# A change to a kernel

A Trainium2 kernel in raw Bass. Each change is traced through the code before it is run; then its result is given, and at the end why.

## The inputs

From the reference program:

~~~python
kernel_name = 'mk_seq_preln_d1_jaxref_r8_f879c2'
~~~

The reference program's inputs, by name, type and shape:

~~~text
L0_attn_x: float32 [8, 512, 128]
L0_attn_w_qkv: float32 [384, 128]
L0_attn_w_proj: float32 [128, 128]
L0_attn_q_norm_w: float32 [8]
L0_attn_k_norm_w: float32 [8]
L0_ffn_signatures_raw: float32 [64, 128]
L0_ffn_knot_values: float32 [8]
L0_ffn_temperature: float32 [1]
L0_ffn_compress_w1: float32 [128, 32]
L0_ffn_compress_b1: float32 [32]
L0_ffn_compress_w2: float32 [32, 2]
L0_ffn_compress_b2: float32 [2]
L0_ffn_spline_w1: float32 [64, 2, 16]
L0_ffn_spline_b1: float32 [64, 16]
L0_ffn_spline_w2: float32 [64, 16, 1]
L0_ffn_spline_b2: float32 [64, 1]
L0_ffn_directions: float32 [64, 128]
L0_ffn_norm_gamma: float32 [128]
L0_ffn_norm_beta: float32 [128]
L0_ffn_output_scale: float32 [1]
~~~

## The kernel

This version passes the check below. Parts that the changes do not touch are left out, as marked.

~~~python
from contextlib import ExitStack
import numpy as np
import concourse.bass as bass
from concourse import mybir
F32 = mybir.dt.float32
BF16 = mybir.dt.bfloat16
ALU = mybir.AluOpType
ACT = mybir.ActivationFunctionType
AX = mybir.AxisListType
P = 128
B, T, D = 8, 512, 128
H, HD = 16, 8
TT = T // P
NT = B * TT
NQ = H // 4
NP = 3
ROWS = 6 * HD
Q_PARTS = (0, 0, 0, 1, 1, 2)
K_PARTS = (0, 1, 2, 0, 1, 0)
SLOTS = 5
SW = 1024
VW = 32
NTILE, TPC, NCL = 64, 8, 8
GRID, COMP, KNOTS = 16, 32, 8
NSC = NCL + NTILE + COMP
TABW = 4 * GRID + 1 + D
EPS_LN, EPS_RMS = 1e-5, 1e-6
SCALE = HD ** -0.5
THETA = 32.0
BIG = 3.0e38
G = 16
C_ID = 0
C_MIN = C_ID + P
C_COS = C_MIN + P
C_SIN = C_COS + TT * HD
C_STEP = C_SIN + TT * HD
C_J = C_STEP + KNOTS
C_PREF = C_J + KNOTS
C_EPS = C_PREF + 8
NCONST = C_EPS + 2
V_QW = 0
V_KW = V_QW + HD
V_KNOT = V_KW + HD
V_TEMP = V_KNOT + KNOTS
# ... lines 45 to 47 left out
V_GAM = V_B2 + 2
V_BET = V_GAM + D
V_OS = V_BET + D
NVEC = V_OS + 1
def unit_of(kb, c):
    hh, gg = c // 2, c % 2
    if kb == 0:
        return 3 * gg, 512 * hh
    if kb == 2:
        return 2, 512 * hh + 256 * gg
    return 3 * gg + 1, 512 * hh + (384 if kb == 3 else 0)
def build(nc, x_d, wqkv_d, wproj_d, sig_d, cw1_d, tab_d, vec_d, const_d, out_d):
    with ExitStack() as ctx:
        def sb(name, shape, dt=F32):
            return ctx.enter_context(nc.sbuf_tensor(name, shape, dt))
        def psum(name, shape):
            return ctx.enter_context(nc.psum_tensor(name, shape, F32))
        def sem(name):
            return ctx.enter_context(nc.semaphore(name))
# ... lines 67 to 70 left out
        const = sb("const", [P, NCONST])
        vec = sb("vec", [P, NVEC])
# ... lines 73 to 86 left out
        xnT = sb("xnT", [P, T])
# ... lines 88 to 94 left out
        rest = sb("rest", [P, 2, T])
        stq = sb("stq", [P, NQ, 2, T], BF16)
        stk = sb("stk", [P, NQ, 2, T], BF16)
        vaug = sb("vaug", [P, TT, H, VW])
        pt = sb("pt", [P, 2, SLOTS * SW])
        oT = sb("oT", [P, 2, T])
        rec = sb("rec", [P, TT, 4])
        on = sb("on", [P, TT, D])
        onT = sb("onT", [P, T])
        st6b = sb("st6b", [P, TT, 6])
        mvb = sb("mvb", [P, TT, 2])
        lnrb = sb("lnrb", [P, 6, TT])
        xf1 = sb("xf1", [P, TT, D])
        xfT = sb("xfT", [P, T])
        gap = sb("gap", [P, 1])
        nrt = sb("nrt", [P, 2])
        dk = sb("dk", [P, KNOTS - 1])
        top = sb("top", [P, NT])
        comp = sb("comp", [P, 2, NT])
        mag = sb("mag", [P, NT])
        st6c = sb("st6c", [P, NT, 6])
        mvc = sb("mvc", [P, NT, 2])
        lnrc = sb("lnrc", [P, 6, NT])
        psS = psum("psS", [P, 2, SW])
        psO = psum("psO", [P, 2, 512])
        psA = psum("psA", [P, 512])
        psC = psum("psC", [P, 512])
        scratch = nc.dram_tensor("stacks", [B, 2, H, 6, HD, T], BF16, kind="Internal").ap()
        (const_in, w_in, x0_in, x1_in, xr_in, out_done, scr_done,
         wsc_ready, rope_ready, zeros_ready,
         stat1, mv1, ln1, r01, nw1, xn_ready, t1_done, xnT_done, z_done, z_copied, sq_done,
         ss_done, lnq, rq0, nwq, rq_done, zn_done, rope_a, rope_b, qkr_done,
         kt_done, p1_done, rest_done, p2_done, parts_done,
         s_ready, exp_done, mask_done, v_ready, pv_done, o_copied, ot_done, rec_done, on_done,
         op_done, onT_done, pr_done, x1_done,
         stat2, mv2, ln2, r02, nw2, xf1_ready, xf_stored, xt_done, xfT_done, sc_done, sc_copied,
         prep_dve, tail_dve, tail_pool, ex_done, u7_ready, line_ready, sel_ready, hot_ready, hot_done,
         hotT_ready, got_done, got_copied, hid_ready, gelu_done, prod_ready, cpre_ready, tanh_done,
         stat3, mv3, ln3, r03, nw3, yn_ready, ygb_ready, out_ready) = [sem(n) for n in (
            "const_in w_in x0_in x1_in xr_in out_done scr_done "
            "wsc_ready rope_ready zeros_ready "
            "stat1 mv1 ln1 r01 nw1 xn_ready t1_done xnT_done z_done z_copied sq_done "
            "ss_done lnq rq0 nwq rq_done zn_done rope_a rope_b qkr_done "
            "kt_done p1_done rest_done p2_done parts_done "
            "s_ready exp_done mask_done v_ready pv_done o_copied ot_done rec_done on_done "
            "op_done onT_done pr_done x1_done "
            "stat2 mv2 ln2 r02 nw2 xf1_ready xf_stored xt_done xfT_done sc_done sc_copied "
            "prep_dve tail_dve tail_pool ex_done u7_ready line_ready sel_ready hot_ready hot_done "
            "hotT_ready got_done got_copied hid_ready gelu_done prod_ready cpre_ready tanh_done "
            "stat3 mv3 ln3 r03 nw3 yn_ready ygb_ready out_ready").split()]
        stack_in = [sem(f"stack_in{j}") for j in range(NQ)]
        NG = NT * NCL
        ptf = pt[:, :, :].rearrange("p a n -> p (a n)")
        got = ptf[:, 0:NT * TABW].rearrange("p (t n) -> p t n", n=TABW)
        step = ptf[:, 0:NG * KNOTS].rearrange("p (g k) -> p g k", k=KNOTS)
        cell = ptf[:, 2048:2048 + NG * (KNOTS - 1)].rearrange("p (g k) -> p g k", k=KNOTS - 1)
        line = ptf[:, 4096:4096 + NG * (KNOTS - 1)].rearrange("p (g k) -> p g k", k=KNOTS - 1)
# ... lines 152 to 162 left out
        xff = xf[:, :, :, :].rearrange("p b t d -> p (b t) d")
        ident = const[:, C_ID:C_ID + P]
        eps_ln = const[:, C_EPS:C_EPS + 1]
        eps_rms = const[:, C_EPS + 1:C_EPS + 2]
        block = ctx.enter_context(nc.Block())
        def over_batches(eng, body):
            body(0)
            with eng.Fori(1, B - 3) as b:
                body(b)
            for b in range(B - 3, B + 1):
                body(b)
        def place(b):
            return b if isinstance(b, int) else 1
        def later(i, n):
            return i >= n if isinstance(i, int) else True
        @block.sync
        def _(sp):
            sp.dma_start(const[:, :], const_d).then_inc(const_in, 16)
            sp.dma_start(xs[:, 0], x_d[0].rearrange("(t p) d -> p t d", p=P)).then_inc(x0_in, 16)
            sp.dma_start(vec[:, :], vec_d.broadcast_to([P, NVEC])).then_inc(w_in, 16)
            sp.dma_start(wqkv[:, :], wqkv_d).then_inc(w_in, 16)
            sp.dma_start(xs[:, 1], x_d[1].rearrange("(t p) d -> p t d", p=P)).then_inc(x1_in, 16)
            sp.dma_start(sig[:, :], sig_d).then_inc(w_in, 16)
            sp.dma_start(wproj[:, :], wproj_d).then_inc(w_in, 16)
            sp.dma_start(wsc[:, NCL + NTILE:NSC], cw1_d).then_inc(w_in, 16)
            sp.dma_start(tab[:, :], tab_d).then_inc(w_in, 16)
            for i in range(2, B):
                sp.dma_start(xs[:, i], x_d[i].rearrange("(t p) d -> p t d", p=P)).then_inc(xr_in, 16)
            def store_parts(i):
                sp.wait_ge(parts_done, (i + 1) * 2)
                for r in range(6):
                    sp.dma_start(scratch[i, 0, :, r], parts[:, 0, Q_PARTS[r], :]).then_inc(scr_done, 16)
                    sp.dma_start(scratch[i, 1, :, r], parts[:, 1, K_PARTS[r], :]).then_inc(scr_done, 16)
            def load_stack(i, j):
                if later(i, 1):
                    sp.wait_ge(s_ready, (i - 1) * (NQ * SLOTS) + (j + 1) * SLOTS)
                for qk, st in ((0, stq), (1, stk)):
                    for hh in range(2):
                        h = 4 * j + 2 * hh
                        sp.dma_start(st[64 * hh:64 * hh + ROWS, j],
                                     scratch[i, qk, h:h + 2].rearrange("g r d t -> (r d) g t"))\
                          .then_inc(stack_in[j], 16)
            store_parts(0)
            sp.wait_ge(scr_done, 12 * 16)
            for j in range(NQ):
                load_stack(0, j)
            store_parts(1)
            def body(b):
                k = place(b)
                if k < B - 1:
                    sp.wait_ge(scr_done, (b + 2) * (12 * 16))
                    for j in range(NQ):
                        load_stack(b + 1, j)
                if k < B - 2:
                    store_parts(b + 2)
            over_batches(sp, body)
            for k in range(NT // G):
                sp.wait_ge(out_ready, k + 1)
                nb = G // TT
                for i in range(k * nb, (k + 1) * nb):
                    sp.dma_start(out_d[i].rearrange("(t p) d -> p t d", p=P), xs[:, i]).then_inc(out_done, 16)
            sp.wait_ge(out_done, B * 16)
        @block.tensor
        def _(pe):
            def transposes(dst, srcs):
                for t, s in enumerate(srcs):
                    ins = nc.tensor.transpose(dst[:, t * P:(t + 1) * P], s, ident)
                return ins
            def norm_transposed(i):
                pe.wait_ge(xn_ready, i + 1)
                if later(i, 2):
                    pe.wait_ge(rest_done, 2 * i - 2)
                elif i == 1:
                    pe.wait_ge(z_copied, TT)
                transposes(psA, [xn[:, t, :] for t in range(TT)]).then_inc(t1_done, 1)
            def project(i, t):
                if t == 0:
                    pe.wait_ge(xnT_done, i + 1)
                else:
                    pe.wait_ge(z_copied, i * TT + t)
                nc.tensor.matmul(psA[:, 0:3 * D], xnT[:, t * P:(t + 1) * P], wqkv[:, :],
                                 start=True, stop=True).then_inc(z_done, 1)
            def qk_transposed(i, qk):
                if qk == 0:
                    pe.wait_ge(qkr_done, i + 1)
                    nxt = min(i + 2, B) if isinstance(i, int) else i + 2
                    pe.wait_ge(z_copied, nxt * TT)
                else:
                    pe.wait_ge(rest_done, 2 * i + 1)
                transposes(psA, [qkr[:, t, qk, :] for t in range(TT)]).then_inc(kt_done, 1)
            def scores(b, j, s):
                g = b * (NQ * SLOTS) + (j * SLOTS + s)
                if s == 0:
                    pe.wait_ge(stack_in[j], (b + 1) * 64)
                if later(g, 2):
                    pe.wait_ge(exp_done, g - 1)
                for c in (0, 2, 1, 3):
                    hh, gg = c // 2, c % 2
                    for kb in range(TT):
                        u, off = unit_of(kb, c)
                        if u != s:
                            continue
                        ins = nc.tensor.matmul(
                            psS[:, (j * SLOTS + s) % 2, off:off + T - kb * P],
                            stk[64 * hh:64 * hh + ROWS, j, gg, kb * P:(kb + 1) * P],
                            stq[64 * hh:64 * hh + ROWS, j, gg, kb * P:T], start=True, stop=True)
                ins.then_inc(s_ready, 1)
            def attend(b, j, kb):
                n = b * NQ + j
                if kb == 0:
                    pe.wait_ge(mask_done, n * SLOTS + SLOTS)
                    pe.wait_ge(v_ready, n + 1)
                    if later(n, 2):
                        pe.wait_ge(o_copied, n - 1)
                for c in range(4):
                    u, off = unit_of(kb, c)
                    ins = nc.tensor.matmul(psO[32 * c:32 * c + VW, j % 2, kb * P:T],
                                           vaug[:, kb, 4 * j + c, :],
                                           pt[:, j % 2, u * SW + off:u * SW + off + T - kb * P],
                                           start=(kb == 0), stop=(kb == TT - 1))
                if kb == TT - 1:
                    ins.then_inc(pv_done, 1)
            def quad_transposed(b, j, free, value):
                n = b * NQ + j
                pe.wait_ge(o_copied, n + 1)
                if free is not None:
                    pe.wait_ge(free, value)
                transposes(psC, [oT[:, j % 2, t * P:(t + 1) * P] for t in range(TT)]).then_inc(ot_done, 1)
            def heads_transposed(i):
                pe.wait_ge(on_done, (i + 1) * NQ)
                transposes(psC, [on[:, t, :] for t in range(TT)]).then_inc(op_done, 1)
            def output_projection(i):
                pe.wait_ge(onT_done, i + 1)
                for t in range(TT):
                    ins = nc.tensor.matmul(psC[:, t * D:(t + 1) * D], onT[:, t * P:(t + 1) * P], wproj[:, :],
                                           start=True, stop=True)
                ins.then_inc(pr_done, 1)
            def router_transposed(i, free, value):
                pe.wait_ge(xf1_ready, i + 1)
                pe.wait_ge(free, value)
                transposes(psC, [xf1[:, t, :] for t in range(TT)]).then_inc(xt_done, 1)
            def router_scores(i):
                pe.wait_ge(xfT_done, i + 1)
                for t in range(TT):
                    ins = nc.tensor.matmul(psC[:, t * NSC:(t + 1) * NSC], xfT[:, t * P:(t + 1) * P], wsc[:, :],
                                           start=True, stop=True)
                ins.then_inc(sc_done, 1)
            def body(b):
                k = place(b)
                for s in range(NQ * SLOTS):
                    j = s // SLOTS
                    jj = (j + 1) % NQ
                    if j < NQ - 1 and k < B:
                        scores(b, jj, s % SLOTS)
                    elif j == NQ - 1 and k < B - 1:
                        scores(b + 1, jj, s % SLOTS)
                    if s % SLOTS > 0 and k < B:
                        attend(b, j, s % SLOTS - 1)
                    if k < B - 3:
                        if s == 3:
                            norm_transposed(b + 3)
                        if s in (5, 7, 9, 11):
                            project(b + 3, (s - 5) // 2)
                    if k < B - 2:
                        if s == 13:
                            qk_transposed(b + 2, 0)
                        if s == 15:
                            qk_transposed(b + 2, 1)
                    if s == 1 and k >= 1:
                        quad_transposed(b - 1, 3, on_done, b * NQ - 1)
                    if s == 3 and k >= 1:
                        heads_transposed(b - 1)
                    if s == 5 and k >= 1:
                        output_projection(b - 1)
                    if s == 6 and k < B:
                        quad_transposed(b, 0, x1_done if k >= 1 else None, b)
                    if s == 11 and k < B:
                        quad_transposed(b, 1, on_done, b * NQ + 1)
                    if s == 13 and k >= 1:
                        if k < B:
                            router_transposed(b - 1, on_done, b * NQ + 2)
                        else:
                            router_transposed(b - 1, x1_done, b)
                    if s == 15 and k >= 1:
                        router_scores(b - 1)
                    if s == 17 and k < B:
                        if k >= 1:
                            quad_transposed(b, 2, sc_copied, b)
                        else:
                            quad_transposed(b, 2, on_done, b * NQ + 2)
            pe.wait_ge(const_in, 16)
            pe.wait_ge(w_in, 6 * 16)
            for i in range(3):
                norm_transposed(i)
                for t in range(TT):
                    project(i, t)
                if i >= 1:
                    qk_transposed(i - 1, 0)
                    qk_transposed(i - 1, 1)
            pe.wait_ge(wsc_ready, 1)
            pe.wait_ge(zeros_ready, 2)
            for s in range(SLOTS):
                scores(0, 0, s)
            over_batches(pe, body)
            pe.wait_ge(hot_ready, 1)
            for q in range(NT // 4):
                if q >= 2:
                    pe.wait_ge(hotT_ready, q - 1)
                bank = (psA, psC)[q % 2]
                for t in range(4):
                    ins = nc.tensor.transpose(bank[0:NTILE, t * P:(t + 1) * P], hot[:, 4 * q + t, :], ident)
                ins.then_inc(hot_done, 1)
            for q in range(NT // 2):
                pe.wait_ge(hotT_ready, q // 2 + 1)
                if q >= 4:
                    pe.wait_ge(got_copied, q - 3)
                for t in range(2):
                    ins = nc.tensor.matmul(psS[:, (q % 4) // 2, (q % 2) * 512 + t * 256:(q % 2) * 512 + t * 256 + TABW],
                                           hotT[:, (2 * q + t) * P:(2 * q + t + 1) * P], tab[:, :],
                                           start=True, stop=True)
                ins.then_inc(got_done, 1)
        @block.scalar
        def _(act):
            nc.scalar.preload_act_table_set("natural_log_exp_and_others")
            def rsqrt_start(out, tmp, in_, scale, eps, log_sem, done_sem, i):
                nc.scalar.activation(tmp, in_, ACT.Ln, bias=eps, scale=scale).then_inc(log_sem, 1)
                act.wait_ge(log_sem, i + 1)
                nc.scalar.activation(out, tmp, ACT.Exp, scale=-0.5).then_inc(done_sem, 1)
            def norm1(i):
                act.wait_ge(mv1, i + 1)
                rsqrt_start(lnr[:, 1, :], lnr[:, 0, :], mv[:, :, 1], 1.0, eps_ln, ln1, r01, i)
            def norm2(i):
                act.wait_ge(mv2, i + 1)
                rsqrt_start(lnrb[:, 1, :], lnrb[:, 0, :], mvb[:, :, 1], 1.0, eps_ln, ln2, r02, i)
            def norm_heads(i):
                act.wait_ge(ss_done, i + 1)
                rsqrt_start(rr[:, 1, :], rr[:, 5, :], rr[:, 0, :], 1.0 / HD, eps_rms, lnq, rq0, i)
            def copy_projected(i, t):
                act.wait_ge(z_done, i * TT + (t + 1))
                if t == 0 and later(i, 1):
                    act.wait_ge(zn_done, i)
                nc.scalar.activation(zqk[:, t, :], psA[:, 0:2 * D], ACT.Copy)
                nc.scalar.activation(vtok[:, i, t, :], psA[:, 2 * D:3 * D], ACT.Copy).then_inc(z_copied, 1)
            def exponentials(b, j, s):
                g = b * (NQ * SLOTS) + (j * SLOTS + s)
                act.wait_ge(s_ready, g + 1)
                if s == 0 and later(b * NQ + j, 2):
                    act.wait_ge(pv_done, b * NQ + (j - 1))
                nc.scalar.activation(pt[:, j % 2, s * SW:(s + 1) * SW], psS[:, (j * SLOTS + s) % 2, :],
                                     ACT.Exp).then_inc(exp_done, 1)
            def body(b):
                k = place(b)
                for s in range(NQ * SLOTS):
                    j = s // SLOTS
                    jj = (j + 1) % NQ
                    if j < NQ - 1 and k < B:
                        exponentials(b, jj, s % SLOTS)
                    elif j == NQ - 1 and k < B - 1:
                        exponentials(b + 1, jj, s % SLOTS)
                    if k < B - 3:
                        if s == 1:
                            norm1(b + 3)
                        if s in (5, 7, 9, 11):
                            copy_projected(b + 3, (s - 5) // 2)
                        if s == 15:
                            norm_heads(b + 3)
                    if k >= 1:
                        if s == 4:
                            act.wait_ge(op_done, b)
                            nc.scalar.activation(onT[:, :], psC[:, :], ACT.Copy).then_inc(onT_done, 1)
                        if s == 8:
                            norm2(b - 1)
                        if s == 14:
                            act.wait_ge(xt_done, b)
                            nc.scalar.activation(xfT[:, :], psC[:, :], ACT.Copy).then_inc(xfT_done, 1)
            act.wait_ge(const_in, 16)
            for i in range(3):
                norm1(i)
                for t in range(TT):
                    copy_projected(i, t)
                norm_heads(i)
            for s in range(SLOTS):
                exponentials(0, 0, s)
            over_batches(act, body)
            act.wait_ge(sc_copied, B)
            nc.scalar.activation(ex.rearrange("p (t c) -> p t c", c=NCL), sc[:, :, 0:NCL], ACT.Exp,
                                 scale=nrt[:, 0:1]).then_inc(ex_done, 1)
            act.wait_ge(sel_ready, 1)
            nc.scalar.activation(ex, sel, ACT.Exp, scale=nrt[:, 0:1]).then_inc(ex_done, 1)
            act.wait_ge(hid_ready, 1)
            nc.scalar.activation(hid, hid, ACT.Gelu).then_inc(gelu_done, 1)
            for q in range(NT // 4):
                act.wait_ge(hot_done, q + 1)
                nc.scalar.activation(hotT[:, q * 4 * P:(q + 1) * 4 * P], (psA, psC)[q % 2][0:NTILE, :], ACT.Copy)\
                  .then_inc(hotT_ready, 1)
            act.wait_ge(cpre_ready, 1)
            nc.scalar.activation(comp[:, :, :], comp[:, :, :], ACT.Tanh).then_inc(tanh_done, 1)
            for q in range(NT // 2):
                act.wait_ge(got_done, q + 1)
                src = psS[:, (q % 4) // 2, (q % 2) * 512:(q % 2) * 512 + 512].rearrange("p (t n) -> p t n", t=2)
                nc.scalar.activation(got[:, 2 * q:2 * q + 2, :], src[:, :, 0:TABW], ACT.Copy).then_inc(got_copied, 1)
            for k in range(NT // G):
                act.wait_ge(mv3, k + 1)
                c = slice(k * G, (k + 1) * G)
                rsqrt_start(lnrc[:, 1, c], lnrc[:, 0, c], mvc[:, c, 1], 1.0, eps_ln, ln3, r03, k)
        @block.vector
        def _(dve):
            ncv = nc.vector
            def prepare():
# ... lines 472 to 474 left out
                def link(ins):
                    n[0] += 1
                    ins.then_inc(prep_dve, 1)
                    dve.wait_ge(prep_dve, n[0])
                ncv.tensor_scalar(sg[:, 0], sig[:, :], 0.3, None, ALU.is_gt)
                link(ncv.tensor_scalar(sg[:, 1], sig[:, :], -0.3, None, ALU.is_lt))
                link(ncv.tensor_tensor(sg[:, 2], sg[:, 0], sg[:, 1], ALU.subtract))
                link(ncv.tensor_tensor(sg[:, 0], sg[:, 2], sig[:, :], ALU.subtract))
                link(ncv.tensor_tensor(wsc[:, NCL:NCL + NTILE], sig[:, :], sg[:, 0], ALU.add))
                tiles = wsc[:, NCL:NCL + NTILE].rearrange("p (c t) -> p t c", t=TPC)
                link(ncv.tensor_tensor(csum[:, 0], tiles[:, 0], tiles[:, 1], ALU.add))
                for t in range(2, TPC):
                    link(ncv.tensor_tensor(csum[:, 0], csum[:, 0], tiles[:, t], ALU.add))
                ncv.tensor_scalar(csum[:, 1], csum[:, 0], 0.0, None, ALU.is_gt)
                link(ncv.tensor_scalar(sg[:, 0, 0:NCL], csum[:, 0], 0.0, None, ALU.is_lt))
                ncv.tensor_tensor(wsc[:, 0:NCL], csum[:, 1], sg[:, 0, 0:NCL], ALU.subtract).then_inc(wsc_ready, 1)
                link(ncv.tensor_scalar(nrt[:, 0:1], vec[:, V_TEMP:V_TEMP + 1], 1e-6, None, ALU.add))
                link(ncv.reciprocal(nrt[:, 1:2], nrt[:, 0:1]))
                ncv.tensor_scalar(nrt[:, 0:1], nrt[:, 1:2], -1.0, None, ALU.mult)
                ncv.tensor_tensor(dk[:, :], vec[:, V_KNOT + 1:V_KNOT + KNOTS], vec[:, V_KNOT:V_KNOT + KNOTS - 1],
                                  ALU.subtract)
                ncv.tensor_scalar(wsq[:, 0], vec[:, V_QW:V_QW + HD], SCALE, None, ALU.mult)
                link(ncv.tensor_copy(wsq[:, 1], vec[:, V_KW:V_KW + HD]))
                cos = const[:, C_COS:C_COS + TT * HD].rearrange("p (t d) -> p t d", t=TT)
                sin = const[:, C_SIN:C_SIN + TT * HD].rearrange("p (t d) -> p t d", t=TT)
                half = HD // 2
                for qk in range(2):
                    w = wsq[:, qk, :].unsqueeze(1)
                    ncv.tensor_tensor(cwt[:, :, qk, :], cos, w.broadcast_to([P, TT, HD]), ALU.mult)
                    ncv.tensor_tensor(swt[:, :, qk, 0:half], sin[:, :, 0:half],
                                      w[:, :, half:HD].broadcast_to([P, TT, half]), ALU.mult)
# ... lines 506 to 508 left out
            def carry():
                ncv.memset(gap[:, :], 0.0)
            def stats(src, st, m, stat_sem, mv_sem, i):
                for t in range(TT):
                    ins = ncv.bn_stats(st[:, t, :], src[:, t, :])
                ins.then_inc(stat_sem, 1)
                dve.wait_ge(stat_sem, i + 1)
                carry()
                for t in range(TT):
                    ins = ncv.bn_aggr(m[:, t, :], st[:, t, :])
                ins.then_inc(mv_sem, 1)
            def refine(v_in, scale, eps, r, buf, nw, i):
                ncv.tensor_scalar(buf[:, 2, :], v_in, scale, eps, ALU.mult, ALU.add)
                ncv.tensor_tensor(buf[:, 3, :], r, r, ALU.mult).then_inc(nw, 1)
                dve.wait_ge(nw, 3 * i + 1)
                ncv.scalar_tensor_tensor(buf[:, 2, :], buf[:, 2, :], -0.5, buf[:, 3, :], ALU.mult, ALU.mult)\
                   .then_inc(nw, 1)
                dve.wait_ge(nw, 3 * i + 2)
                return ncv.scalar_tensor_tensor(buf[:, 4, :], buf[:, 2, :], 1.5, r, ALU.add, ALU.mult)\
                    .then_inc(nw, 1)
            def norm1_stats(i):
                if isinstance(i, int) and i < 2:
                    dve.wait_ge((x0_in, x1_in)[i], 16)
                else:
                    dve.wait_ge(xr_in, 16 * (B - 2))
                stats(xs[:, i], st6, mv, stat1, mv1, i)
            def norm1(i):
                dve.wait_ge(r01, i + 1)
                refine(mv[:, :, 1], 1.0, EPS_LN, lnr[:, 1, :], lnr, nw1, i)
                dve.wait_ge(nw1, 3 * i + 3)
                if later(i, 1):
                    dve.wait_ge(t1_done, i)
                for t in range(TT):
                    ins = ncv.tensor_scalar(xn[:, t, :], xs[:, i, t, :], mv[:, t, 0:1], lnr[:, 4, t:t + 1],
                                            ALU.subtract, ALU.mult)
                ins.then_inc(xn_ready, 1)
            def copy_norm(i):
                dve.wait_ge(t1_done, i + 1)
                if later(i, 1):
                    dve.wait_ge(z_done, i * TT)
                ncv.tensor_copy(xnT[:, :], psA[:, :]).then_inc(xnT_done, 1)
            def head_sums(i):
                dve.wait_ge(sq_done, i + 1)
                if later(i, 1):
                    dve.wait_ge(nwq, 3 * i)
                ncv.tensor_reduce(rr[:, 0, :], sq[:, :, :].rearrange("p t (g d) -> p (t g) d", d=HD),
                                  axis=AX.X, op=ALU.add).then_inc(ss_done, 1)
            def head_norm(i):
                dve.wait_ge(rq0, i + 1)
                if later(i, 1):
                    dve.wait_ge(zn_done, i)
                refine(rr[:, 0, :], 1.0 / HD, EPS_RMS, rr[:, 1, :], rr, nwq, i)
            def split(i, qk):
                dve.wait_ge(kt_done, 2 * i + (qk + 1))
                if qk == 0 and later(i, 1):
                    dve.wait_ge(scr_done, 12 * 16 * i)
                    dve.wait_ge(parts_done, 2 * i)
                ncv.tensor_copy(parts[:, qk, 0, :], psA[:, :]).then_inc(p1_done, 1)
                dve.wait_ge(p1_done, 2 * i + (qk + 1))
                ncv.tensor_tensor(rest[:, qk, :], psA[:, :], parts[:, qk, 0, :], ALU.subtract).then_inc(rest_done, 1)
                dve.wait_ge(rest_done, 2 * i + (qk + 1))
                ncv.tensor_copy(parts[:, qk, 1, :], rest[:, qk, :]).then_inc(p2_done, 1)
            def causal(b, j, s):
                g = b * (NQ * SLOTS) + (j * SLOTS + s)
                dve.wait_ge(exp_done, g + 1)
                w = pt[:, j % 2, s * SW:(s + 1) * SW]
                lim = const[:, C_MIN:C_MIN + P]
                if s == 2:
                    v = w.rearrange("p (a q) -> p a q", a=4)[:, :, 0:P]
                    m = lim.unsqueeze(1).broadcast_to([P, 4, P])
                    ncv.tensor_tensor(v, v, m, ALU.min).then_inc(mask_done, 1)
                    return
                v = w.rearrange("p (a q) -> p a q", a=2)
                m = lim.unsqueeze(1).broadcast_to([P, 2, P])
                ins = ncv.tensor_tensor(v[:, :, 0:P], v[:, :, 0:P], m, ALU.min)
                if s % 3 == 1:
                    ins = ncv.tensor_tensor(v[:, :, 384:512], v[:, :, 384:512], m, ALU.min)
                ins.then_inc(mask_done, 1)
            def copy_quad(b, j):
                n = b * NQ + j
                dve.wait_ge(pv_done, n + 1)
                if later(n, 2):
                    dve.wait_ge(ot_done, n - 1)
                ncv.tensor_copy(oT[:, j % 2, :], psO[:, j % 2, :]).then_inc(o_copied, 1)
# ... lines 593 to 603 left out
            def residual(i):
                dve.wait_ge(pr_done, i + 1)
                ncv.tensor_tensor(xs[:, i], psC[:, :].rearrange("p (t d) -> p t d", t=TT), xs[:, i], ALU.add)\
                   .then_inc(x1_done, 1)
                dve.wait_ge(x1_done, i + 1)
                carry()
                stats(xs[:, i], st6b, mvb, stat2, mv2, i)
            def norm2(i):
                dve.wait_ge(r02, i + 1)
                refine(mvb[:, :, 1], 1.0, EPS_LN, lnrb[:, 1, :], lnrb, nw2, i)
                dve.wait_ge(nw2, 3 * i + 3)
                if later(i, 1):
                    dve.wait_ge(xt_done, i)
                    dve.wait_ge(xf_stored, i)
                for t in range(TT):
                    ins = ncv.tensor_scalar(xf1[:, t, :], xs[:, i, t, :], mvb[:, t, 0:1], lnrb[:, 4, t:t + 1],
                                            ALU.subtract, ALU.mult)
                ins.then_inc(xf1_ready, 1)
            def copy_scores(i):
                dve.wait_ge(sc_done, i + 1)
                ncv.tensor_copy(sc4[:, i], psC[:, 0:TT * NSC]).then_inc(sc_copied, 1)
            sc4 = sc[:, :, :].rearrange("p (b t) n -> p b (t n)", b=B)
            def body(b):
                k = place(b)
                for s in range(NQ * SLOTS):
                    j = s // SLOTS
                    jj = (j + 1) % NQ
                    if k < B - 3 and s == 0:
                        norm1_stats(b + 3)
                    if j < NQ - 1 and k < B:
                        causal(b, jj, s % SLOTS)
                    elif j == NQ - 1 and k < B - 1:
                        causal(b + 1, jj, s % SLOTS)
                    if k >= 1:
                        if s == 0:
                            copy_quad(b - 1, 3)
                        if s == 2:
                            normalise(b - 1, 3)
                        if s == 6:
                            residual(b - 1)
                        if s == 9:
                            norm2(b - 1)
                        if s == 16:
                            copy_scores(b - 1)
                    if k < B:
                        if s in (5, 10, 15):
                            copy_quad(b, s // SLOTS - 1)
                        if s == 7:
                            normalise(b, 0)
                        if s == 12:
                            normalise(b, 1)
                        if s == 18:
                            normalise(b, 2)
                    if k < B - 2:
                        if s == 14:
                            split(b + 2, 0)
                        if s == 16:
                            split(b + 2, 1)
                    if k < B - 3:
                        if s == 2:
                            norm1(b + 3)
                        if s == 4:
                            copy_norm(b + 3)
                        if s == 14:
                            head_sums(b + 3)
                        if s == 16:
                            head_norm(b + 3)
            prepare()
            for i in range(3):
                norm1_stats(i)
                norm1(i)
                copy_norm(i)
                head_sums(i)
                head_norm(i)
                if i >= 1:
                    split(i - 1, 0)
                    split(i - 1, 1)
            for s in range(SLOTS):
                causal(0, 0, s)
            over_batches(dve, body)
            n = [0]
            def link(ins):
                n[0] += 1
                ins.then_inc(tail_dve, 1)
                dve.wait_ge(tail_dve, n[0])
            def first_of_largest(src, dst):
                g3, e3, p3, d3 = (a.rearrange("p (t c) -> p t c", c=NCL) for a in (src, eq, pref, dst))
                link(ncv.tensor_reduce(top[:, :], g3, axis=AX.X, op=ALU.max))
                link(ncv.tensor_tensor(e3, g3, top[:, :].unsqueeze(2).broadcast_to([P, NT, NCL]), ALU.is_ge))
                link(ncv.tensor_tensor(p3, e3, const[:, C_PREF:C_PREF + 8].unsqueeze(1).broadcast_to([P, NT, NCL]),
                                       ALU.mult))
                link(ncv.tensor_reduce(top[:, :], p3, axis=AX.X, op=ALU.max))
                link(ncv.tensor_tensor(d3, p3, top[:, :].unsqueeze(2).broadcast_to([P, NT, NCL]), ALU.is_equal))
            def calibrate(r):
                dve.wait_ge(ex_done, r + 1)
                link(ncv.tensor_scalar(ex, ex, 1.0, None, ALU.add))
                link(ncv.reciprocal(gate, ex))
                ncv.tensor_scalar(u7, gate, float(KNOTS - 1), None, ALU.mult).then_inc(u7_ready, 1)
                dve.wait_ge(u7_ready, r + 1)
                link(ncv.tensor_tensor(step, u7.unsqueeze(2).broadcast_to([P, NG, KNOTS]),
# ... lines 704 to 759 left out
            def norm3(k):
                c = slice(k * G, (k + 1) * G)
                dve.wait_ge(r03, k + 1)
                refine(mvc[:, c, 1], 1.0, EPS_LN, lnrc[:, 1, c], lnrc[:, :, c], nw3, k)
                dve.wait_ge(nw3, 3 * k + 3)
                for t in range(k * G, (k + 1) * G):
                    ins = ncv.tensor_scalar(xff[:, t, :], xff[:, t, :], mvc[:, t, 0:1], lnrc[:, 4, t:t + 1],
                                            ALU.subtract, ALU.mult)
                ins.then_inc(yn_ready, 1)
            def residual_out(k):
                c = slice(k * G, (k + 1) * G)
                dve.wait_ge(ygb_ready, k + 1)
                ncv.tensor_tensor(xsf[:, c, :], xsf[:, c, :], xff[:, c, :], ALU.add).then_inc(out_ready, 1)
            for k in range(NT // G):
                spline_out(k)
                norm3(k)
            for k in range(NT // G):
                residual_out(k)
        @block.gpsimd
        def _(pool):
            ncg = nc.gpsimd
            one = const[:, C_J + 1:C_J + 2].unsqueeze(1)
            ncg.memset(vaug[:, :, :, :], 0.0).then_inc(zeros_ready, 1)
            pool.wait_ge(const_in, 16)
            pool.wait_ge(zeros_ready, 1)
            ncg.memset(vaug[:, :, :, HD:HD + 1], 1.0).then_inc(zeros_ready, 1)
            pool.wait_ge(zeros_ready, 2)
            def squares(i):
                pool.wait_ge(z_copied, (i + 1) * TT)
                if later(i, 1):
                    pool.wait_ge(ss_done, i)
                ncg.tensor_tensor(sq[:, :, :], zqk[:, :, :], zqk[:, :, :], ALU.mult).then_inc(sq_done, 1)
            def rotate(i):
                pool.wait_ge(nwq, 3 * i + 3)
                if later(i, 1):
                    pool.wait_ge(qkr_done, i)
                groups = TT * 2 * H
# ... lines 797 to 810 left out
                if later(i, 1):
                    pool.wait_ge(kt_done, 2 * i)
                ncg.tensor_tensor(q4, z4, cw.broadcast_to([P, 2 * TT, H, HD]), ALU.mult).then_inc(rope_a, 1)
                pool.wait_ge(rope_a, i + 1)
                ncg.tensor_tensor(q4, q4, b4, ALU.add).then_inc(qkr_done, 1)
            def split(i, qk):
                n = 2 * i + (qk + 1)
                pool.wait_ge(p2_done, n)
                ncg.tensor_tensor(parts[:, qk, 2, :], rest[:, qk, :], parts[:, qk, 1, :], ALU.subtract)\
                   .then_inc(parts_done, 1)
            def values(b, j):
                if later(b, 1):
                    pool.wait_ge(pv_done, b * NQ + (j - (NQ - 1)))
                else:
                    pool.wait_ge(z_copied, TT)
                v = vtok[:, b, :, 32 * j:32 * j + 32].rearrange("p t (c d) -> p t c d", d=HD)
                ncg.tensor_tensor(vaug[:, :, 4 * j:4 * j + 4, 0:HD], v,
                                  one.unsqueeze(1).broadcast_to([P, TT, 4, HD]), ALU.mult)\
                   .then_inc(v_ready, 1)
            def store_xf(i):
                pool.wait_ge(xf1_ready, i + 1)
                ncg.tensor_tensor(xf[:, i], xf1[:, :, :], one.broadcast_to([P, TT, D]), ALU.mult).then_inc(xf_stored, 1)
            def body(b):
                k = place(b)
                if 1 <= k:
                    store_xf(b - 1)
                if k < B - 1:
                    values(b + 1, 0)
                    values(b + 1, 1)
                if k < B - 3:
                    squares(b + 3)
                if k < B - 1:
                    values(b + 1, 2)
                if k < B - 2:
                    split(b + 2, 0)
                    split(b + 2, 1)
                if k < B - 3:
                    rotate(b + 3)
                if k < B - 1:
                    values(b + 1, 3)
# ... lines 851 to 865 left out
            def lines(r):
                pool.wait_ge(u7_ready, r + 1)
                shape = [P, NG, KNOTS - 1]
                ncg.tensor_tensor(line, u7.unsqueeze(2).broadcast_to(shape),
                                  const[:, C_J:C_J + KNOTS - 1].unsqueeze(1).broadcast_to(shape), ALU.subtract)\
                   .then_inc(tail_pool, 1)
                pool.wait_ge(tail_pool, r + 1)
                ncg.tensor_tensor(line, line, dk[:, :].unsqueeze(1).broadcast_to(shape), ALU.mult)\
                   .then_inc(line_ready, 1)
# ... lines 875 to 899 left out
    both = np.concatenate([cos, cos], -1).transpose(1, 0, 2)
# ... lines 901 to 909 left out
def kernel(**inputs):
# ... lines 911 to 931 left out
    args = [nc.dram_tensor(k, v.shape, mybir.dt.from_np(v.dtype), kind="ExternalInput").ap()
            for k, v in arrays.items()]
    out = nc.dram_tensor("out", (B, T, D), F32, kind="ExternalOutput").ap()
# ... lines 935 to 938 left out
~~~

## The check

Each version is built for the chip and then run in the instruction-level simulator with its race detector on. The run must end, and the outputs must be finite and agree with the reference within bounds. A version can fail by a data race, a semaphore race, a deadlock, NaN or inf, wrong values, a read of memory that it has not written, or a refusal by the build. The simulator fills memory that was never written with NaN and refuses most reads of bytes that still belong to an earlier tile. The race detector takes semaphore waits and drains, with what follows from them, as order. Queue order serves between TensorE's matmuls and transposes, except in the row-tile case below; on another engine it does not order a compute instruction's write after an earlier compute instruction's read, whatever the distance. It also counts as data races, when nothing orders them, two engines on one PSUM bank and 32-partition quadrant, reads included; two matmuls from different row tiles of one tiling mode into one bank and quadrant; and two Pool instructions in which different Q7 cores both read or both write the same 16 partitions, the cores being counted from each operand's start partition. A wait on an engine's compute instruction covers its earlier compute instructions. Most reads of SBUF or PSUM bytes last written under another tensor's name are refused, padding included.

## Change 1, to the kernel above

~~~diff
--- before.py
+++ after.py
@@ -15,6 +15,7 @@
 NQ = H // 4
 NP = 3
 ROWS = 6 * HD
+SROWS = ROWS + NP
 Q_PARTS = (0, 0, 0, 1, 1, 2)
 K_PARTS = (0, 1, 2, 0, 1, 0)
 SLOTS = 5
@@ -28,6 +29,8 @@
 SCALE = HD ** -0.5
 THETA = 32.0
 BIG = 3.0e38
+MASKED = -1.0e30
+SAFE = 64.0
 G = 16
 C_ID = 0
 C_MIN = C_ID + P
@@ -107,6 +110,14 @@
         xf1 = sb("xf1", [P, TT, D])
         xfT = sb("xfT", [P, T])
         gap = sb("gap", [P, 1])
+        wabs = sb("wabs", [P, 4])
+        beyond = sb("beyond", [P, 1], mybir.dt.int32)
+        ident_b = sb("ident_b", [P, P], BF16)
+        above_b = sb("above_b", [P, P], BF16)
+        nmax = sb("nmax", [P, 2, TT * 4])
+        nmax_b = sb("nmax_b", [P, 2, TT * 4], BF16)
+        nparts = sb("nparts", [P, TT * 4, NP])
+        shift = sb("shift", [4 * NP, T], BF16)
         nrt = sb("nrt", [P, 2])
         dk = sb("dk", [P, KNOTS - 1])
         top = sb("top", [P, NT])
@@ -128,6 +139,7 @@
          s_ready, exp_done, mask_done, v_ready, pv_done, o_copied, ot_done, rec_done, on_done,
          op_done, onT_done, pr_done, x1_done,
          stat2, mv2, ln2, r02, nw2, xf1_ready, xf_stored, xt_done, xfT_done, sc_done, sc_copied,
+         beyond_ready, smax_ready, smax_read, nmax_step, nmax_ready, shift_ps, shift_ready, shift_in,
          prep_dve, tail_dve, tail_pool, ex_done, u7_ready, line_ready, sel_ready, hot_ready, hot_done,
          hotT_ready, got_done, got_copied, hid_ready, gelu_done, prod_ready, cpre_ready, tanh_done,
          stat3, mv3, ln3, r03, nw3, yn_ready, ygb_ready, out_ready) = [sem(n) for n in (
@@ -139,6 +151,7 @@
             "s_ready exp_done mask_done v_ready pv_done o_copied ot_done rec_done on_done "
             "op_done onT_done pr_done x1_done "
             "stat2 mv2 ln2 r02 nw2 xf1_ready xf_stored xt_done xfT_done sc_done sc_copied "
+            "beyond_ready smax_ready smax_read nmax_step nmax_ready shift_ps shift_ready shift_in "
             "prep_dve tail_dve tail_pool ex_done u7_ready line_ready sel_ready hot_ready hot_done "
             "hotT_ready got_done got_copied hid_ready gelu_done prod_ready cpre_ready tanh_done "
             "stat3 mv3 ln3 r03 nw3 yn_ready ygb_ready out_ready").split()]
@@ -171,6 +184,13 @@
                 body(b)
             for b in range(B - 3, B + 1):
                 body(b)
+        def either(eng, main):
+            eng.wait_ge(beyond_ready, 1)
+            far = eng.value_load(beyond[0:1, 0:1], min_val=0, max_val=1)
+            with eng.If(far > 0):
+                main(True)
+            with eng.Else():
+                main(False)
         def place(b):
             return b if isinstance(b, int) else 1
         def later(i, n):
@@ -203,6 +223,7 @@
                                      scratch[i, qk, h:h + 2].rearrange("g r d t -> (r d) g t"))\
                           .then_inc(stack_in[j], 16)
             store_parts(0)
+            sp.wait_ge(zeros_ready, 2)
             sp.wait_ge(scr_done, 12 * 16)
             for j in range(NQ):
                 load_stack(0, j)
@@ -250,6 +271,28 @@
                 else:
                     pe.wait_ge(rest_done, 2 * i + 1)
                 transposes(psA, [qkr[:, t, qk, :] for t in range(TT)]).then_inc(kt_done, 1)
+            def maxima(b, j):
+                n = b * NQ + j
+                pe.wait_ge(stack_in[j], (b + 1) * 64)
+                if later(n, 1):
+                    pe.wait_ge(exp_done, n * SLOTS - 1)
+                for e in range(4 * TT):
+                    c, qb = e // TT, e % TT
+                    hh, gg = c // 2, c % 2
+                    if later(n, 1) or e >= 2:
+                        pe.wait_ge(smax_read, n * (4 * TT) + (e - 1))
+                    bank = psS[:, j % 2, (e % 2) * 512:(e % 2) * 512 + 512]
+                    nc.tensor.matmul(bank[:, 0:(qb + 1) * P],
+                                     stq[64 * hh:64 * hh + ROWS, j, gg, qb * P:(qb + 1) * P],
+                                     stk[64 * hh:64 * hh + ROWS, j, gg, 0:(qb + 1) * P], start=True, stop=False)
+                    nc.tensor.matmul(bank[:, qb * P:(qb + 1) * P], ident_b[:, :], above_b[:, :],
+                                     start=False, stop=True).then_inc(smax_ready, 1)
+                pe.wait_ge(nmax_ready, n + 1)
+                for qb in range(TT):
+                    ins = nc.tensor.transpose(psS[0:4 * NP, j % 2, qb * P:(qb + 1) * P],
+                                              nparts[:, qb * 4:(qb + 1) * 4, :].rearrange("p c r -> p (c r)"), ident)
+                ins.then_inc(shift_ps, 1)
+                pe.wait_ge(shift_in, (n + 1) * 64)
             def scores(b, j, s):
                 g = b * (NQ * SLOTS) + (j * SLOTS + s)
                 if s == 0:
@@ -264,8 +307,8 @@
                             continue
                         ins = nc.tensor.matmul(
                             psS[:, (j * SLOTS + s) % 2, off:off + T - kb * P],
-                            stk[64 * hh:64 * hh + ROWS, j, gg, kb * P:(kb + 1) * P],
-                            stq[64 * hh:64 * hh + ROWS, j, gg, kb * P:T], start=True, stop=True)
+                            stk[64 * hh:64 * hh + SROWS, j, gg, kb * P:(kb + 1) * P],
+                            stq[64 * hh:64 * hh + SROWS, j, gg, kb * P:T], start=True, stop=True)
                 ins.then_inc(s_ready, 1)
             def attend(b, j, kb):
                 n = b * NQ + j
@@ -307,11 +350,16 @@
                     ins = nc.tensor.matmul(psC[:, t * NSC:(t + 1) * NSC], xfT[:, t * P:(t + 1) * P], wsc[:, :],
                                            start=True, stop=True)
                 ins.then_inc(sc_done, 1)
-            def body(b):
+            def body(b, exact):
                 k = place(b)
                 for s in range(NQ * SLOTS):
                     j = s // SLOTS
                     jj = (j + 1) % NQ
+                    if exact and s % SLOTS == 0:
+                        if j < NQ - 1 and k < B:
+                            maxima(b, jj)
+                        elif j == NQ - 1 and k < B - 1:
+                            maxima(b + 1, jj)
                     if j < NQ - 1 and k < B:
                         scores(b, jj, s % SLOTS)
                     elif j == NQ - 1 and k < B - 1:
@@ -361,9 +409,13 @@
                     qk_transposed(i - 1, 1)
             pe.wait_ge(wsc_ready, 1)
             pe.wait_ge(zeros_ready, 2)
-            for s in range(SLOTS):
-                scores(0, 0, s)
-            over_batches(pe, body)
+            def main(exact):
+                if exact:
+                    maxima(0, 0)
+                for s in range(SLOTS):
+                    scores(0, 0, s)
+                over_batches(pe, lambda b: body(b, exact))
+            either(pe, main)
             pe.wait_ge(hot_ready, 1)
             for q in range(NT // 4):
                 if q >= 2:
@@ -410,11 +462,23 @@
                     act.wait_ge(pv_done, b * NQ + (j - 1))
                 nc.scalar.activation(pt[:, j % 2, s * SW:(s + 1) * SW], psS[:, (j * SLOTS + s) % 2, :],
                                      ACT.Exp).then_inc(exp_done, 1)
-            def body(b):
+            def load_shift(b, j):
+                n = b * NQ + j
+                act.wait_ge(shift_ready, n + 1)
+                for c in range(4):
+                    hh, gg = c // 2, c % 2
+                    act.dma_start(stq[64 * hh + ROWS:64 * hh + SROWS, j, gg, :], shift[c * NP:(c + 1) * NP, :])\
+                       .then_inc(shift_in, 16)
+            def body(b, exact):
                 k = place(b)
                 for s in range(NQ * SLOTS):
                     j = s // SLOTS
                     jj = (j + 1) % NQ
+                    if exact and s % SLOTS == 0:
+                        if j < NQ - 1 and k < B:
+                            load_shift(b, jj)
+                        elif j == NQ - 1 and k < B - 1:
+                            load_shift(b + 1, jj)
                     if j < NQ - 1 and k < B:
                         exponentials(b, jj, s % SLOTS)
                     elif j == NQ - 1 and k < B - 1:
@@ -441,9 +505,13 @@
                 for t in range(TT):
                     copy_projected(i, t)
                 norm_heads(i)
-            for s in range(SLOTS):
-                exponentials(0, 0, s)
-            over_batches(act, body)
+            def main(exact):
+                if exact:
+                    load_shift(0, 0)
+                for s in range(SLOTS):
+                    exponentials(0, 0, s)
+                over_batches(act, lambda b: body(b, exact))
+            either(act, main)
             act.wait_ge(sc_copied, B)
             nc.scalar.activation(ex.rearrange("p (t c) -> p t c", c=NCL), sc[:, :, 0:NCL], ACT.Exp,
                                  scale=nrt[:, 0:1]).then_inc(ex_done, 1)
@@ -493,6 +561,17 @@
                 ncv.tensor_scalar(nrt[:, 0:1], nrt[:, 1:2], -1.0, None, ALU.mult)
                 ncv.tensor_tensor(dk[:, :], vec[:, V_KNOT + 1:V_KNOT + KNOTS], vec[:, V_KNOT:V_KNOT + KNOTS - 1],
                                   ALU.subtract)
+                ncv.tensor_reduce(wabs[:, 0:1], vec[:, V_QW:V_QW + HD], axis=AX.X, op=ALU.max,
+                                  apply_absolute_value=True)
+                link(ncv.tensor_reduce(wabs[:, 1:2], vec[:, V_KW:V_KW + HD], axis=AX.X, op=ALU.max,
+                                       apply_absolute_value=True))
+                link(ncv.tensor_tensor(wabs[:, 2:3], wabs[:, 0:1], wabs[:, 1:2], ALU.mult))
+                ncv.tensor_scalar(beyond[:, :], wabs[:, 2:3], SAFE / (HD * SCALE), None, ALU.is_gt)\
+                   .then_inc(beyond_ready, 1)
+                ncv.tensor_copy(ident_b[:, :], ident)
+                link(ncv.tensor_scalar(xnT[:, 0:P], const[:, C_MIN:C_MIN + P], 0.0, MASKED, ALU.is_gt, ALU.mult))
+                link(ncv.tensor_scalar(xnT[:, P:2 * P], ident, MASKED, None, ALU.mult))
+                link(ncv.tensor_tensor(above_b[:, :], xnT[:, 0:P], xnT[:, P:2 * P], ALU.subtract))
                 ncv.tensor_scalar(wsq[:, 0], vec[:, V_QW:V_QW + HD], SCALE, None, ALU.mult)
                 link(ncv.tensor_copy(wsq[:, 1], vec[:, V_KW:V_KW + HD]))
                 cos = const[:, C_COS:C_COS + TT * HD].rearrange("p (t d) -> p t d", t=TT)
@@ -568,6 +647,33 @@
                 ncv.tensor_tensor(rest[:, qk, :], psA[:, :], parts[:, qk, 0, :], ALU.subtract).then_inc(rest_done, 1)
                 dve.wait_ge(rest_done, 2 * i + (qk + 1))
                 ncv.tensor_copy(parts[:, qk, 1, :], rest[:, qk, :]).then_inc(p2_done, 1)
+            def maxima(b, j):
+                n = b * NQ + j
+                for e in range(4 * TT):
+                    c, qb = e // TT, e % TT
+                    dve.wait_ge(smax_ready, n * (4 * TT) + (e + 1))
+                    if e == 0 and later(n, 1):
+                        dve.wait_ge(nmax_ready, n)
+                    ncv.tensor_reduce(nmax[:, 0, qb * 4 + c:qb * 4 + c + 1],
+                                      psS[:, j % 2, (e % 2) * 512:(e % 2) * 512 + (qb + 1) * P],
+                                      axis=AX.X, op=ALU.max, negate=True).then_inc(smax_read, 1)
+                dve.wait_ge(smax_read, (n + 1) * (4 * TT))
+                if later(n, 1):
+                    dve.wait_ge(shift_ps, n)
+                for r in range(NP):
+                    if r < NP - 1:
+                        ncv.tensor_copy(nmax_b[:, r, :], nmax[:, r, :]).then_inc(nmax_step, 1)
+                        dve.wait_ge(nmax_step, n * 4 + (2 * r + 1))
+                        ncv.tensor_copy(nparts[:, :, r], nmax_b[:, r, :])
+                        dst = nmax[:, 1, :] if r == 0 else nparts[:, :, 2]
+                        ins = ncv.tensor_tensor(dst, nmax[:, r, :], nmax_b[:, r, :], ALU.subtract)
+                        ins.then_inc(nmax_step, 1)
+                        dve.wait_ge(nmax_step, n * 4 + (2 * r + 2))
+                ncv.memset(gap[:, :], 0.0).then_inc(nmax_ready, 1)
+                dve.wait_ge(shift_ps, n + 1)
+                if later(n, 1):
+                    dve.wait_ge(shift_in, n * 64)
+                ncv.tensor_copy(shift[:, :], psS[0:4 * NP, j % 2, 0:512]).then_inc(shift_ready, 1)
             def causal(b, j, s):
                 g = b * (NQ * SLOTS) + (j * SLOTS + s)
                 dve.wait_ge(exp_done, g + 1)
@@ -623,11 +729,16 @@
                 dve.wait_ge(sc_done, i + 1)
                 ncv.tensor_copy(sc4[:, i], psC[:, 0:TT * NSC]).then_inc(sc_copied, 1)
             sc4 = sc[:, :, :].rearrange("p (b t) n -> p b (t n)", b=B)
-            def body(b):
+            def body(b, exact):
                 k = place(b)
                 for s in range(NQ * SLOTS):
                     j = s // SLOTS
                     jj = (j + 1) % NQ
+                    if exact and s % SLOTS == 0:
+                        if j < NQ - 1 and k < B:
+                            maxima(b, jj)
+                        elif j == NQ - 1 and k < B - 1:
+                            maxima(b + 1, jj)
                     if k < B - 3 and s == 0:
                         norm1_stats(b + 3)
                     if j < NQ - 1 and k < B:
@@ -678,9 +789,13 @@
                 if i >= 1:
                     split(i - 1, 0)
                     split(i - 1, 1)
-            for s in range(SLOTS):
-                causal(0, 0, s)
-            over_batches(dve, body)
+            def main(exact):
+                if exact:
+                    maxima(0, 0)
+                for s in range(SLOTS):
+                    causal(0, 0, s)
+                over_batches(dve, lambda b: body(b, exact))
+            either(dve, main)
             n = [0]
             def link(ins):
                 n[0] += 1
@@ -779,6 +894,8 @@
         def _(pool):
             ncg = nc.gpsimd
             one = const[:, C_J + 1:C_J + 2].unsqueeze(1)
+            ncg.memset(stk[:, :, :, :], 1.0)
+            ncg.memset(stq[:, :, :, :], 0.0)
             ncg.memset(vaug[:, :, :, :], 0.0).then_inc(zeros_ready, 1)
             pool.wait_ge(const_in, 16)
             pool.wait_ge(zeros_ready, 1)
~~~

### Trace

1. The diff in order.
   - Constants: `SROWS = 51`, `MASKED`, `SAFE`.
   - SBUF: `wabs`, `beyond` (int32), `ident_b`, `above_b`, `nmax`, `nmax_b`, `nparts`, `shift`.
   - Eight semaphores, in both name lists.
   - `either`: a wait, a `value_load`, If/Else.
   - SP: wait on `zeros_ready` 2 before the first stack load.
   - PE: `maxima`, 51-row `scores`, `main` under `either`.
   - ACT: `load_shift`, `main` under `either`.
   - DVE: `prepare` writes `wabs`, `beyond`, the masks (scratch in `xnT`); `maxima`; `main` under `either`.
   - Pool: memsets of `stk` to 1 and `stq` to 0.

2. Semaphore names. Tuple and string both gain `beyond_ready smax_ready smax_read nmax_step nmax_ready shift_ps shift_ready shift_in` at the same place, so the unpacking matches. About 100 names stay below the 256 on the core, of which some are reserved. The new SBUF is 16+4+256+256+128+64+192+1024 = 1940 bytes per partition before padding; growth is small and the full total cannot be formed.

3. Do the longer operands read unwritten rows? `scores` now reads partitions 0..50 and 64..114 of `stk` and `stq`. The loads fill 0..47 and 64..111. Rows 48..50 and 112..114 come from the Pool memsets of whole tensors, under the same names. PE runs `pe.wait_ge(zeros_ready, 2)` before any score, and both memsets stand before the vaug memsets on Pool. A wait on a Pool instruction covers its earlier ones.

4. Can a memset land on top of loaded data? SP has `sp.wait_ge(zeros_ready, 2)` before `load_stack(0, j)`. Later loads follow in SP's order. Pool reaches count 2 after `const_in` alone, with nothing that needs the stacks, so this wait makes no cycle. The two memsets touch different tensors from partition 0, so each Q7 core keeps its own partitions.

5. Arithmetic without the shift: three added rows contribute 1.0 × 0.0 = 0. The loads never touch those rows, so they stay 1 and 0 through b = 7, and the scores keep their values.

6. Row tiles. K = 48 and K = 51 both need a 64-row tile at 0 or 64. In `scores`, `unit_of` sends hh = 0 to offsets below 512 and hh = 1 to 512 and above, for kb = 2 too (512·hh + 256·gg). The row tiles therefore use separate banks of the slot.

7. `prepare`. The two reductions read `vec`. The printed code before them already uses `vec` (V_TEMP) and `sig`. The first const read in the old code was `cos`, with every line between it and the head printed and no wait there, so the wait on const has to stand in the omitted head (472 to 474); those lines are not guessed at further. `wabs[:, 0:1]` has no increment, but the next reduction's link covers it. The product is linked before `beyond` reads it.

8. Scratch in `xnT`: both halves are linked before `above_b` reads them, and the `above_b` instruction is linked too, so `copy_norm(0)` writes `xnT` after that read. `ident_b` is covered by the following links. No other engine has touched `xnT` yet.

9. `either`. PE, ACT and DVE each wait `beyond_ready >= 1`; the single increment is on the instruction that writes `beyond`. `is_gt` yields 0 or 1 into int32, within `min_val=0, max_val=1`. All three engines read the same word, which is never rewritten, so they choose the same branch. DVE also waits on its own write, as the Trainium skill's VectorE page requires for a same-engine read after write. SP and Pool run the same code for either branch.

10. Which branch? The threshold is 64/(8·0.35355) = 22.6 on the product of the largest norm weights. The drawn inputs are not visible; ordinary weights near one give 0. Both paths deserve tracing.

11. Else path: `main(False)` issues the former prologue and `over_batches` with the former body. Counts on `s_ready`, `exp_done` and `mask_done` are unchanged. The cyclic structure is that of the passing order, and no remaining instruction waits on a shift semaphore.

12. Exact path, PSUM. For n = 0, e = 0 and 1 write the two banks of slot 0; e = 2 waits `smax_read >= 1`, so the reader of e = 0 is done. For n = 1, `exp_done >= 4` frees slot 1, last used by score g = 3; e = 0 waits `smax_read >= 15`, and DVE's read of slot 0 was finished through `shift_in` already. At e = 8 the row tile changes to 64: bank 0 was last written by e = 6, and `smax_read >= 7` covers it. The identity matmul has K = 128 and adds after the first, with start False, inside the columns just started. Last trip: n = 31, e = 15 waits 31·16+14 = 510, reached by the reads through e = 13.

13. Exact path, values. `above_b` has partition = query and column = key; C_MIN is used as [key, query], positive where query is at or past key. The subtraction removes the diagonal, leaving −1e30 where column > row, that is, key > query. That is the correct mask. `nparts[:, c, r]` transposes to row 3c + r, and `load_shift` takes rows 3c..3c+2 for head c. Three parts sum to minus the maximum against the ones rows.

14. Exact path, counts. `nmax_step` gains 4 per n: waits 4n+1, +2, +3, +4. `shift_in` gains 4·16 = 64, and PE waits the full (n+1)·64 before the next shift can be issued, so no partial counts mix. `shift` is rewritten after `shift_in >= 64n`. `nparts` is rewritten after `shift_ps >= n`. `nmax_ready` sits on a memset behind the `nparts` writes, so the transposes see them.

15. Could the exact order lock? At s = 5, PE waits for DVE reductions; DVE reaches them after s = 4, whose `copy_norm` needs `t1_done` from PE at s = 3. ACT at s = 5 waits for the shift after finishing `onT` at s = 4. At s = 15, DVE has passed `split(b+2,0)`, needing PE's s = 13. No cycle appears.

16. Operands: the transpose is fp32 into fp32 PSUM with 12 output partitions; DVE reads one PSUM input at a time; the ACT DMA is bf16 to bf16, SBUF to SBUF. The Trainium skill does not say how `negate` or `apply_absolute_value` is built; no printed line shows a conflict.

17. Weighing: no fault was found on either branch. The riskiest new access is the read of rows 48..50 and 112..114 by `scores`, closed by `pe.wait_ge(zeros_ready, 2)` with SP's matching wait. What remains open is the builder's handling of the loops under If. The forecast is a pass.

Verdict before the run: it passes the check (chance of passing: 80 in 100).

### Result

The version passed the check.

## Why change 1 passed

A near version failed with a data race:

~~~text
RaceCondition: Serialization hazard (Pool instruction with Q7 core 0 writing SBUF partitions 32-47 then Pool instruction with Q7 core 2 writing SBUF partitions 32-47): the earlier instruction is Pool instruction #6 and engine Pool is only synchronized with Pool instructions through #4 when the current instruction issues; two Q7 cores both reading, or both writing, the same 16 SBUF partitions at the same time can corrupt data and hang the Pool engine (seen on trn2 hardware). Make the Pool engine wait for the earlier instruction's completion before it issues the current one.
Earlier instruction:
[cut]
~~~

From that version to this one:

~~~diff
--- before.py
+++ after.py
@@ -895,7 +895,6 @@
             ncg = nc.gpsimd
             one = const[:, C_J + 1:C_J + 2].unsqueeze(1)
-            for lo in (32, 96):
-                ncg.memset(stk[lo:lo + 32, :, :, :], 1.0)
-                ncg.memset(stq[lo:lo + 32, :, :, :], 0.0)
+            ncg.memset(stk[:, :, :, :], 1.0)
+            ncg.memset(stq[:, :, :, :], 0.0)
             ncg.memset(vaug[:, :, :, :], 0.0).then_inc(zeros_ready, 1)
             pool.wait_ge(const_in, 16)
~~~

The easiest place to break is the new Pool prologue. `scores` now reads `SROWS` = 51 rows, so rows 48 to 50 and 112 to 114 of `stk` and `stq` need a writer before the first score.

The near version wrote them with `for lo in (32, 96)`, using memsets that start at partition 32 or 96. The message gives the rule: two Q7 cores may not both write the same 16 partitions unless Pool waits between them. In a memset starting at 32, core 0 writes 32-47. In a memset starting at 0, core 2 writes them. The pair is likely one of the `lo` = 32 memsets and the following `ncg.memset(vaug[:, :, :, :], 0.0)`, because no Pool wait stands between them. The message names no tensors.

Here `ncg.memset(stk[:, :, :, :], 1.0)` and `ncg.memset(stq[:, :, :, :], 0.0)` start at partition 0, as do both `vaug` memsets, so each core keeps its own 16 partitions.

The whole-tensor fills also cover rows the loads write. SP's `sp.wait_ge(zeros_ready, 2)` before the first `load_stack` keeps those loads after the fills. PE's own wait for 2 orders the score reads. A wait on a Pool instruction covers its earlier ones, by the check's rules.

On a chip. No chip run of this version is shown, and a pass in the simulator leaves that open.

The trace in hindsight. Step 4 decided it: both fills start at partition 0, and SP waits before loading. Step 3 gives the reader's order. The recount agrees: 1940 bytes, threshold 22.6, PE's last `smax_read` wait 510, 4 `nmax_step` increments and 64 `shift_in` per quad. Step 7 rests on left-out lines of `prepare` for the wait on `const`. Step 10's "ordinary weights near one give 0" is a guess, since the inputs are not printed. The pass shows that the build accepts `either` with the loops under If, and the reductions' extra arguments. Which branch ran is not shown, so steps 12 to 15 on the exact path stay a reading; the branch not taken is not run.

To carry over. When a change adds Pool memsets next to others with no Pool wait between, compare the start partitions of the operands: starts that differ can give the same 16 partitions to two Q7 cores even where the tensors differ. When a fill is widened to a whole tensor, check that later loads into it wait for the fill.
